# A change to a kernel

A Trainium2 kernel in raw Bass. Each change is traced through the code before it is run; then its result is given, and at the end why.

## The inputs

From the reference program:

~~~python
kernel_name = 'mk_seq_postln_d1_jaxref_r8_d1e1ea'
~~~

The reference program's inputs, by name, type and shape:

~~~text
L0_attn_x: float32 [2, 1024, 256]
L0_attn_wq_w: float32 [256, 256]
L0_attn_wq_b: float32 [256]
L0_attn_wk_w: float32 [64, 256]
L0_attn_wk_b: float32 [64]
L0_attn_wv_w: float32 [64, 256]
L0_attn_wv_b: float32 [64]
L0_attn_cp_w: float32 [256, 256]
L0_attn_cp_b: float32 [256]
L0_ffn_gate_w: float32 [16, 256]
L0_ffn_gate_b: float32 [16]
L0_ffn_w1_shared: float32 [256, 176]
L0_ffn_w2_shared: float32 [176, 256]
L0_ffn_w3_shared: float32 [256, 176]
L0_ffn_w1_routed: float32 [16, 256, 176]
L0_ffn_w2_routed: float32 [16, 176, 256]
L0_ffn_w3_routed: float32 [16, 256, 176]
~~~

## The kernel

This version passes the check below. Parts that the changes do not touch are left out, as marked.

~~~python
from contextlib import ExitStack
import concourse.bass as bass
import numpy as np
from concourse import mybir
F32 = mybir.dt.float32
F32R = mybir.dt.float32r
BF16 = mybir.dt.bfloat16
U16 = mybir.dt.uint16
U32 = mybir.dt.uint32
ALU = mybir.AluOpType
ACT = mybir.ActivationFunctionType
AX_X = mybir.AxisListType.X
P = 128
B, T, C = 2, 1024, 256
NH, G = 16, 4
NKV = NH // G
HD = C // NH
KVW = NKV * HD
KC = C // P
TT = T // P
HALF = 512
NHALF = T // HALF
TH = HALF // P
NE, HID, TOPK = 16, 176, 4
# ... lines 25 to 34 left out
ROWS = len(PAIRS) * HD
MROWS = 2
QROWS = ROWS + MROWS
NSLOT = 3
# ... lines 39 to 45 stand in the diff
REG = B * T + P
META = 3 * TOPK
ROW = C + META
NTILE = 2 * -(-(B * T * TOPK // P + NE) // 2)
# ... lines 50 to 55 left out
NXS, NYS, NSEL, AHEAD = 3, 2, 6, 3
NSCAT = 8
HEADGROUPS = [(b, q, g) for b in range(B) for q in range(NHALF) for g in range(NKV)]
NK = len(HEADGROUPS)
def max_units(q):
    if q:
        return [(i, (h,), c, HALF, c0) for i in range(TH, TT) for h in range(G) for c0, c in ((0, HALF), (HALF, (i + 1) * P - HALF))]
    units = [(0, (0, 1, 2, 3), P, P, 0)] + [(1, (h, h + 1), 2 * P, 2 * P, 0) for h in (0, 2)]
    units += [(i, (h,), (i + 1) * P, HALF, 0) for i in (2, 3) for h in range(G)]
    return units
# ... lines 66 to 75 stand in the diff
def rows_items(b, q):
    items = []
    for s in range(TH + 3):
        for lag, name in ((0, "yT"), (1, "cp"), (2, "ln"), (3, "x1T")):
            if 0 <= s - lag < TH:
# ... lines 81 to 88 stand in the diff
LAND = 2.3
LAND_W = 6.0
def span(kind, item):
    if kind == "xT":
# ... lines 93 to 96 left out
        return 1.8, 0, 0.6
    if kind == "smax":
        q = HEADGROUPS[item[1]][1]
        i, heads, n, _, c0 = max_units(q)[item[2]]
# ... lines 101 to 114 stand in the diff
def weight_units():
    after = {("wA", 0, 3): [("evac", 0)]}
    units = [("wA", 3 * c, min(3 * c + 3, NX)) for c in range(6)]
    units += [("wB", 3 * c, min(3 * c + 3, NX)) for c in range(6)]
    units += [("wU", e) for e in range(10)]
    projected = [("split", B - 1, m, half) for m in range(KC + 1) for half in range(NHALF)] + [("v", B - 1), ("wT", 3)]
    after[("wB", 0, 3)] = projected
    after[("wU", 1)] = [("kload", B - 1, half) for half in range(NHALF)]
    after[("wU", 2)] = [("pv", NK // B - 1, len(exp_steps(1)) - 1)]
    after[("wU", 5)] = [("qload", s) for s in range(NK // 2)]
# ... lines 125 to 134 stand in the diff
        need = []
        if kind == "proj":
            _, b, m, half = item
            need = [("xT", b, KC - 1, half), ("wT", 1)]
            if b:
                need += [("kload", b - 1, half), ("qload", 2 * half), ("qload", 2 * half + 1)]
        elif kind == "v":
            need = [("xT", item[1], KC - 1, NHALF - 1), ("wT", 2)]
        elif kind == "xT" and item[1]:
            need = [("v", item[1] - 1), ("proj", item[1] - 1, KC, 1)]
        elif kind == "split":
            need = [("proj",) + item[1:]]
        elif kind == "kload":
            need = [("split", item[1], 0, item[2])]
            if item[1:] == (0, 0):
                need.append(("split", 0, 1, 0))
        elif kind == "qload":
            s = item[1]
            b, q, g = HEADGROUPS[2 * s]
            need = [("split", b, 1 + g // 2, q)]
            if s >= NSLOT:
                last = 2 * (s - NSLOT) + 1
                need.append(("st", last, len(exp_steps(HEADGROUPS[last][1])) - 1, G - 1))
# ... lines 158 to 163 stand in the diff
                need.append(("mrow", item[1] - 1))
        elif kind == "st":
            _, k, n, h = item
            need = [("mrow", k)]
# ... lines 168 to 170 left out
        elif kind == "pv":
            _, k, n = item
            need = [("st", k, n, G - 1), ("v", HEADGROUPS[k][0])]
            if n == 0 and k:
                need.append(("evac", k - 1))
        elif kind == "evac":
            need = [("pv", item[1], len(exp_steps(HEADGROUPS[item[1]][1])) - 1)]
            if item[1] >= 2:
                need.append(("norm", item[1] - 2))
        elif kind == "norm":
            need = [("evac", item[1])]
# ... lines 182 to 184 left out
        elif kind == "yT":
            _, b, i = item
            need = [("norm", (b * NHALF + i // TH) * NKV + NKV - 1)]
        elif kind == "cp":
            need = [("yT",) + item[1:], ("wT", 3)]
        elif kind == "ln":
            need = [("cp",) + item[1:]]
        elif kind == "x1T":
            need = [("ln",) + item[1:]]
        elif kind == "gate":
            need = [("x1T", item[1], item[2] * TH + TH - 1)]
        elif kind == "route":
            need = [("gate",) + item[1:]]
        elif kind == "rank":
            need = [("route",) + item[1:]]
        elif kind == "list":
            need = [("rank", B - 1, NHALF - 2)]
# ... lines 202 to 204 left out
        if kind in S_KINDS and len(rings["S"]) >= 4:
            at_ = max(at_, rings["S"][-4])
        if kind in T_KINDS and len(rings["T"]) >= 3:
            at_ = max(at_, rings["T"][-3])
        return at_
    def start(item):
        t = ready(item)
# ... lines 212 to 221 stand in the diff
            return max(t, clock["sp"])
        return max(t, clock["pe"])
    def put(item):
        kind = item[0]
        t = start(item)
        pe, act, dve = span(kind, item)
        end = t
# ... lines 229 to 234 left out
        if kind in T_KINDS:
            rings["T"].append(end + HOP)
        if kind in S_KINDS:
            rings["S"].append(end + HOP)
        end += HOP
        if kind in ("split", "cp") or kind == "st" and item[3] == G - 1 and exp_steps(HEADGROUPS[item[1]][1])[item[2]][2]:
            while scatters and max(clock["pool"], scatters[0][0]) + 1.05 <= end + 0.2:
                scatter()
# ... lines 243 to 249 stand in the diff
            clock["sp"] = end = t if item == ("qload", 0) else t + 0.65 * len(PAIRS)
            end += LAND
        elif kind == "mrow":
            clock["sp"] = max(clock["sp"], end) + 0.65
            end = clock["sp"] + LAND - 0.65
        elif kind in ("ln", "gate"):
# ... lines 256 to 261 left out
        at_, item = scatters.pop(0)
        seq.append(item)
        clock["pool"] = max(clock["pool"], at_) + 1.05
    def behind(last):
        busy = clock["pe"]
        if background and (last or clock["sp"] <= busy and len(parts) < 3
# ... lines 268 to 272 left out
            clock["sp"] = max(clock["sp"], clock["pe"]) + (2.6 if u[0] == "wB" else 1.3)
            seq.append(("wload",) + u)
            parts.append((clock["sp"] + LAND_W, u))
        if lows and (last or lows[0][0] <= busy and clock["dve"] <= busy + 0.3):
            u = lows.pop(0)[1]
# ... lines 278 to 285 stand in the diff
                lows.append((clock["act"] + HOP, u))
            else:
                clock["pool"] = max(clock["pool"], clock["act"]) + 1.7
            seq.append(("wsplit",) + u)
        if scatters and (last or max(scatters[0][0], clock["pool"]) <= busy + 1.0):
            scatter()
    exps = [("st", k, n, h) for k, n in STEPS for h in range(G)]
    pvs = [("pv", k, n) for k, n in STEPS]
    loads = []
    for s in range(NK // 2):
        b, q, g = HEADGROUPS[2 * s]
        if g == 0:
            loads.append(("kload", b, q))
# ... lines 299 to 316 stand in the diff
        found = []
        for rank, stream in enumerate(streams):
            if at[rank] == len(stream):
                continue
            item = stream[at[rank]]
            t = start(item)
# ... lines 323 to 329 stand in the diff
                wait = max(wait, 0.3)
            found.append((wait if wait > 0.05 else 0.0, rank))
        return sorted(found)
    def take(rank):
        item = streams[rank][at[rank]]
        at[rank] += 1
        put(item)
        for e, busy in enumerate(span(item[0], item)):
# ... lines 338 to 346 left out
        for item in seq[state[2]:]:
# ... lines 348 to 393 left out
S_NO, T_NO = count(*S_KINDS), count(*T_KINDS)
BEFORE_LATE = {"S": sum(i[0] in S_KINDS for i in SEQ), "T": sum(i[0] in T_KINDS for i in SEQ)}
PV_NO, EVAC_NO = count("pv"), count("evac")
PROJ_NO, CP_NO, LN_NO = count("proj"), count("cp"), count("ln")
SEL_NO = {item: n + 1 for n, item in enumerate(
    i for i in SEQ if i[0] == "st" and i[3] == G - 1 and exp_steps(HEADGROUPS[i[1]][1])[i[2]][2])}
# ... lines 400 to 406 stand in the diff
AORDER = [u for u in WORDER if u[0] != "wB"]
BORDER = [u for u in WORDER if u[0] == "wB"]
def attention_moe(nc, x, wq_w, wq_b, wk_w, wk_b, wv_w, wv_b, cp_w, cp_b, gate_w, gate_b,
                  w1_shared, w2_shared, w3_shared, w1_routed, w2_routed, w3_routed,
                  rot_q, rot_k, expert_of, iota_e, out):
# ... lines 412 to 414 left out
    with ctx:
        def sem(name):
            return ctx.enter_context(nc.semaphore(name))
# ... lines 418 to 420 left out
        def sb(name, shape, dt=F32):
            width = 2 if dt is BF16 else 4
            size = -(-int(np.prod(shape[1:])) * width // 32) * 32
            t = nc.alloc_sbuf_tensor_at(name, shape, dt, offset=place[0])
            place[0] += size
            assert place[0] <= TOP, name
            return t
        ident = sb("ident", [P, P])
        ident_b = sb("ident_b", [P, P], BF16)
        mask_b = sb("mask_b", [P, P], BF16)
        tri_b = sb("tri_b", [P, P], BF16)
        ones_b = sb("ones_b", [P, P], BF16)
        eps_pow = sb("eps_pow", [P, TH])
# ... lines 434 to 437 left out
        gb_b = sb("gb_b", [P, NE])
        iota_b = sb("iota_b", [P, NE])
        regb = sb("regb", [P, NE])
        m128 = sb("m128", [P, NE])
        one16 = sb("one16", [P, NE])
        base = sb("base", [P, NE])
# ... lines 444 to 464 left out
        MX = sb("MX", [P, 2, G, TH])
        M2 = sb("M2", [P, MROWS, G * TH], BF16)
        MT = sb("MT", [MROWS * G * TH, P], BF16)
        st1 = sb("st1", [P, 6])
# ... lines 469 to 474 stand in the diff
        st2 = sb("st2", [P, 2, 6])
        mv2 = sb("mv2", [P, NSHP, 2, 2])
        ve2 = sb("ve2", [P, NSHP, 2])
# ... lines 478 to 494 left out
        weights = place[0]
        wB = sb("wB", [P, NX, C], F32R)
# ... lines 497 to 509 left out
        wq_n = sb("wq_n", [P, KC, C])
        wk_n = sb("wk_n", [KVW, C])
# ... lines 512 to 514 left out
        rq = sb("rq", [P, KC, P])
        rk = sb("rk", [KVW, KVW])
        bq_n = sb("bq_n", [P, KC])
        bk_n = sb("bk_n", [KVW, 1])
# ... lines 519 to 524 left out
        xT = sb("xT", [P, KC, T])
        rest = sb("rest", [P, NREST, HALF])
        kp = sb("kp", [KVW, 3, T], BF16)
        KS = [sb("KS0", [QROWS, NKV, T], BF16)]
        V = [sb("V0", [P, TT, NKV, 2 * HD])]
# ... lines 530 to 537 left out
        O = sb("O", [P, 2, HALF])
        yT = sb("yT", [P, 2, KC, P])
# ... lines 540 to 543 left out
        x1T = sb("x1T", [P, KC, HALF])
# ... lines 545 to 553 left out
        psY = pb("psY", [P, 2, HALF], F32, moe)
        moe.close()
        att = ExitStack()
        psS = pb("psS", [P, 4, HALF], F32, att)
# ... lines 558 to 569 stand in the diff
        s_T = sem("s_T")
        s_Tfree = sem("s_Tfree")
        s_part1 = sem("s_part1")
        s_part2 = sem("s_part2")
        s_part3 = sem("s_part3")
        s_kload = [[sem(f"s_kload{b}_{h}") for h in range(NHALF)] for b in range(B)]
        s_qload = [sem(f"s_qload{i}") for i in range(NSLOT)]
        s_m2 = sem("s_m2")
        s_mrow = sem("s_mrow")
        s_res = sem("s_res")
        s_diag = sem("s_diag")
        s_pv = sem("s_pv")
# ... lines 582 to 587 stand in the diff
        s_slot = sem("s_slot")
        s_scat = [sem(f"s_scat{i}") for i in range(GROUPS)]
        s_dve = sem("s_dve")
# ... lines 591 to 630 left out
        x1 = x1row[:, :, 0:C]
        ID, WT, DT = slice(C, C + TOPK), slice(C + TOPK, C + 2 * TOPK), slice(C + 2 * TOPK, ROW)
        def tile_of(b, i):
            return b * TT + i
# ... lines 635 to 648 left out
        @block.sync
        def _(sp):
            def xload(b, half):
                t0 = b * T + half * HALF
# ... lines 653 to 670 stand in the diff
            def queries_part(s, part):
                b, q, g = HEADGROUPS[2 * s]
                m = g // 2
                sp.wait_ge((s_part1, s_part2, s_part3)[part], PROJ_NO[("proj", b, 1 + m, q)])
# ... lines 675 to 678 left out
            def load_weights(u):
# ... lines 680 to 688 left out
                if u[0] == "wA":
                    parts = [(wA_raw[:, :, 1, :], slice(0, KA))]
                else:
                    parts = [(wB_raw[0:KB, :, :], slice(KA, HID)), (wB_raw[KB2:KB2 + KB, :, :], slice(KA, HID))]
# ... lines 693 to 715 left out
            def run(item):
# ... lines 717 to 723 left out
                elif kind == "qload":
                    s = item[1]
                    if s >= NSLOT:
                        last = 2 * (s - NSLOT) + 1
                        sp.wait_ge(s_T, T_NO[("st", last, len(exp_steps(HEADGROUPS[last][1])) - 1, G - 1)])
# ... lines 729 to 733 left out
                        xload(1, 1)
                    if s == 3:
                        sp.wait_ge(s_const, CONSTS)
                        sp.dma_start(xs_dram[NE * REG:NE * REG + NE * P, :].rearrange("(m p) c -> p m c", p=P),
# ... lines 738 to 744 stand in the diff
                elif kind == "wload":
                    freed(item[1:])
                    load_weights(item[1:])
            for item in SEQ:
# ... lines 749 to 752 left out
            sp.wait_ge(s_S, S_NO[LASTCP])
            for u in LASTU[4:]:
                load_weights(u)
            def pads(e0):
                if e0 == 0:
                    sp.wait_ge(s_bi, 1)
                _, rows = nc.values_load_multi_w_load_instructions(
# ... lines 760 to 763 left out
            sp.wait_ge(s_S, S_NO[LASTGATE])
            sp.wait_ge(s_Sfree, S_NO[("list", 0)])
# ... lines 766 to 768 left out
            for n in range(NRP):
# ... lines 770 to 773 left out
                if n % 2 == 0:
                    _, rows = nc.values_load_multi_w_load_instructions(
# ... lines 776 to 797 left out
        def _(pool):
            chain = [0]
            def link(ins):
                chain[0] += 1
                ins.then_inc(s_pool, 1)
                pool.wait_ge(s_pool, chain[0])
            for m in (ident, ident_b, mask_b, padrow):
                nc.gpsimd.memset(m[:, :], 0.0).then_inc(s_const, 1)
            for m in (tri_b, ones_b):
                nc.gpsimd.memset(m[:, :], 1.0).then_inc(s_const, 1)
            pool.wait_ge(s_const, 6)
            for m in (ident, ident_b):
                nc.gpsimd.affine_select(out=m[:, :], in_=m[:, :], compare_op=ALU.not_equal, fill=1.0, base=0,
                                        pattern=[[-1, P]], channel_multiplier=1).then_inc(s_const, 1)
            nc.gpsimd.affine_select(out=mask_b[:, :], in_=mask_b[:, :], compare_op=ALU.is_ge, fill=NEG, base=0,
                                    pattern=[[-1, P]], channel_multiplier=1).then_inc(s_const, 1)
            nc.gpsimd.affine_select(out=tri_b[:, :], in_=tri_b[:, :], compare_op=ALU.is_ge, fill=0.0, base=-1,
                                    pattern=[[1, P]], channel_multiplier=-1).then_inc(s_const, 1)
            nc.gpsimd.memset(eps_pow[:, :], -0.5).then_inc(s_const, 1)
            nc.gpsimd.memset(padrow[:, ID], -1.0).then_inc(s_const, 1)
            pool.dma_start(cp_n[:, :, :], cp_w.rearrange("(m p) c -> p m c", p=P)).then_inc(s_wload2, 16)
            pool.dma_start(cpb_b[:, :], cp_b.partition_broadcast(P)).then_inc(s_wload2, 16)
            pool.dma_start(gb_b[:, :], gate_b.partition_broadcast(P)).then_inc(s_wload2, 16)
            pool.dma_start(iota_b[:, :], iota_e.partition_broadcast(P)).then_inc(s_wload2, 16)
            nc.gpsimd.iota(x1row[:, :, DT], pattern=[[P * TOPK, NT], [1, TOPK]], base=-FAR, channel_multiplier=TOPK,
                           allow_small_or_imprecise_dtypes=True).then_inc(s_const, 1)
            nc.gpsimd.iota(jcol[:, :], pattern=[[0, 1]], base=0, channel_multiplier=1,
# ... lines 825 to 830 stand in the diff
                if n == 0:
                    pool.wait_ge(s_slot, h + 1)
                    pool.wait_ge(s_const, CONSTS)
# ... lines 834 to 837 left out
            def run(item):
                kind = item[0]
                if kind == "split":
                    _, b, m, half = item
                    n = PROJ_NO[("proj", b, m, half)] - 1
                    rows = KVW if m == 0 else P
                    part = (kp if m == 0 else qp[:, m - 1, :, :])[:, :, half * HALF:(half + 1) * HALF]
                    pool.wait_ge(s_part2, n + 1)
                    nc.gpsimd.tensor_tensor(part[:, 2, :], rest[0:rows, n % NREST, :], part[:, 1, :], ALU.subtract).then_inc(s_part3, 1)
                elif kind == "norm":
                    b, i = divmod(item[1], NHALF * NKV)
                    if item[1] == 0:
                        pool.wait_ge(s_wload2, 16 * WLOADS2)
                    if i == 0:
                        pool.wait_ge(s_T, T_NO[("xT", b, KC - 1, NHALF - 1)])
                    row = x1[:, tile_of(b, i), :]
                    nc.gpsimd.tensor_tensor(row, row, cpb_b[:, :], ALU.add).then_inc(s_res, 1)
                elif item in SEL_NO:
                    _, k, n, _ = item
                    pool.wait_ge(s_Tfree, T_NO[item])
                    blk = prob[:, (PV_NO[("pv", k, n)] - 1) % NPROB, :, 0:P]
                    nc.gpsimd.affine_select(out=blk, in_=blk, compare_op=ALU.is_ge, fill=0.0, base=0,
                                            pattern=[[0, G], [1, P]], channel_multiplier=-1).then_inc(s_diag, 1)
# ... lines 861 to 867 stand in the diff
                    nc.gpsimd.memset(wB_raw[:, :, :], 0.0).then_inc(s_wzero, 1)
                elif kind == "wsplit":
                    u = item[1:]
                    if u[0] == "wB":
# ... lines 872 to 874 left out
                    nc.gpsimd.tensor_tensor(lo, raw, hi.bitcast(F32), ALU.subtract).then_inc(s_wlo, 1)
# ... lines 876 to 883 left out
            def choose(n):
# ... lines 885 to 893 left out
                nc.gpsimd.tensor_scalar(dst[:, j, :], prs[:, j, :, 1, 0], float(FAR), None, ALU.add).then_inc(s_sel, 1)
# ... lines 895 to 905 left out
            for n in range(NRP):
# ... lines 907 to 909 left out
                if NSCAT + n < TH * TOPK:
                    scatter_rows(B - 1, NHALF - 1, NSCAT + n)
            for n in range(NSHP):
                pool.wait_ge(s_var2, n + 1)
# ... lines 914 to 922 stand in the diff
                kind = item[0]
                if kind in T_KINDS:
                    ps = psR2 if item in LATE else psT[:, (T_NO[item] - 1) % 3, :]
                if kind == "st":
# ... lines 927 to 931 left out
                    act.wait_ge(s_T, T_NO[item])
                    nc.scalar.activation(prob[:, step % NPROB, h, 0:HALF - c0], ps[:, 0:HALF - c0], ACT.Exp).then_inc(s_Tfree, 1)
                elif kind == "evac":
                    k = item[1]
                    if k >= 2:
                        act.wait_ge(s_S, S_NO[("norm", k - 2)])
                    act.wait_ge(s_pv, PV_NO[("pv", k, len(exp_steps(HEADGROUPS[k][1])) - 1)])
                    nc.scalar.copy(O[:, k % 2, :], psO[:, :]).then_inc(s_evac, 1)
                elif kind == "wT":
                    act.wait_ge(s_T, T_NO[item])
                    if item[1] == 0:
                        nc.scalar.copy(wqT[:, :, :], ps.rearrange("p (k o) -> p k o", k=KC)).then_inc(s_Tfree, 1)
# ... lines 944 to 961 left out
                elif kind == "proj":
                    _, b, m, half = item
                    rows = KVW if m == 0 else P
                    part = (kp if m == 0 else qp[:, m - 1, :, :])[:, :, half * HALF:(half + 1) * HALF]
                    bias = bk[:, 0:1] if m == 0 else bq[:, m - 1:m]
# ... lines 967 to 972 left out
                    act.wait_ge(s_S, S_NO[item])
                    nc.scalar.activation(part[:, 0, :], psS[0:rows, (S_NO[item] - 1) % 4, 0:HALF], ACT.Identity,
                                         bias=bias).then_inc(s_part1, 1)
                elif kind == "split":
                    _, b, m, half = item
                    n = PROJ_NO[("proj", b, m, half)] - 1
                    rows = KVW if m == 0 else P
                    part = (kp if m == 0 else qp[:, m - 1, :, :])[:, :, half * HALF:(half + 1) * HALF]
                    act.wait_ge(s_Sfree, S_NO[("proj", b, m, half)])
                    nc.scalar.copy(part[:, 1, :], rest[0:rows, n % NREST, :]).then_inc(s_part2, 1)
# ... lines 983 to 988 stand in the diff
                    if h and i % TH == 0:
                        act.wait_ge(s_S, S_NO[("gate",) + divmod(h - 1, NHALF)])
                    act.wait_ge(s_T, T_NO[item])
                    nc.scalar.copy(x1T[:, :, (i % TH) * P:(i % TH + 1) * P],
                                   ps[:, 0:C].rearrange("p (k t) -> p k t", k=KC)).then_inc(s_Tfree, 1)
                elif kind == "route":
                    _, b, q = item
                    act.wait_ge(s_Sfree, S_NO[("gate", b, q)])
                    nc.scalar.activation(lg[:, :, :], lg[:, :, :], ACT.Tanh, scale=0.5).then_inc(s_th, 1)
                elif kind == "wsplit":
                    u = item[1:]
                    act.wait_ge(s_w[u], 16 * loads_of(u))
                    if u[0] == "wB":
# ... lines 1002 to 1004 left out
                        nc.scalar.copy(wB[0:KB2, u[1]:u[2], :], wB_raw[0:KB2, u[1]:u[2], :]).then_inc(s_whi, 1)
                    else:
                        hi, lo, raw = weight_part(u)
                        nc.scalar.copy(hi, raw).then_inc(s_whi, 1)
# ... lines 1009 to 1036 left out
            def scaled(m):
# ... lines 1038 to 1044 left out
                nc.scalar.activation(ys[:, n % NYS, 0, :], psY[:, 0, 0:C], ACT.Identity,
                                     scale=prs[:, n % NSEL, 0, 0, 0:1]).then_inc(s_y0, 1)
            act.wait_ge(s_pv, len(PV_NO))
            for i in range(-2, NPAIR + 2):
# ... lines 1049 to 1062 left out
                for u in LAST_AT.get(i, ()):
                    act.wait_ge(s_w[u], 32)
                    hi, lo, raw = weight_part(u)
                    nc.scalar.copy(hi, raw).then_inc(s_whi2, 1)
            for n in range(NSHP):
                act.wait_ge(s_shift, n + 1)
                for t in range(2):
                    row = x1[:, 2 * n + t, :]
                    nc.scalar.activation(row, sum_bank(n) if t else row, ACT.Identity, scale=rs2[:, n, t:t + 1],
                                         bias=sh2[:, n, t:t + 1]).then_inc(s_norm2, 1)
        @block.vector
        def _(dve):
            chain = [0]
            def link(ins):
# ... lines 1077 to 1092 stand in the diff
                    dve.wait_ge(s_S, S_NO[item])
# ... lines 1094 to 1099 stand in the diff
                    rows = KVW if m == 0 else P
                    part = (kp if m == 0 else qp[:, m - 1, :, :])[:, :, half * HALF:(half + 1) * HALF]
                    bias = bk[:, 0:1] if m == 0 else bq[:, m - 1:m]
# ... lines 1103 to 1105 left out
                    nc.vector.scalar_tensor_tensor(out=rest[0:rows, n % NREST, :], in0=ps[0:rows, 0:HALF], scalar=bias,
                                                   in1=part[:, 0, :], op0=ALU.add, op1=ALU.subtract).then_inc(s_Sfree, 1)
                elif kind == "v":
                    b = item[1]
                    nc.vector.tensor_tensor(V[b][:, :, :, 0:HD], ps[:, 0:HALF].rearrange("p (i v d) -> p i v d", i=TT, v=NKV),
                                            bv_b[:, :].rearrange("p (v d) -> p v d", v=NKV).unsqueeze(1)
                                            .to_broadcast([P, TT, NKV, HD]), ALU.add).then_inc(s_Sfree, 1)
                elif kind == "smax":
# ... lines 1114 to 1119 left out
                    nc.vector.tensor_reduce(out=MX[:, c0 // HALF, heads[0]:heads[-1] + 1, i - TH * q], in_=src, op=ALU.max,
                                            axis=AX_X).then_inc(s_Sfree, 1)
                    if n == len(max_units(q)) - 1:
                        dve.wait_ge(s_Sfree, S_NO[item])
                        mx = MX[:, 0, :, :].rearrange("p h i -> p (h i)")
                        if q:
                            link(nc.vector.tensor_tensor(mx, mx, MX[:, 1, :, :].rearrange("p h i -> p (h i)"), ALU.max))
# ... lines 1127 to 1137 stand in the diff
                    if g == 0 and k >= 2 * NKV:
                        dve.wait_ge(s_T, T_NO[("yT", b - 1, q * TH + TH - 1)])
                    if k:
                        dve.wait_ge(s_Sfree, S_NO[("norm", k - 1)])
# ... lines 1142 to 1144 left out
                    nc.vector.tensor_tensor(y[q][:, :, g * KVW:(g + 1) * KVW].rearrange("p i (h d) -> p i h d", h=G),
                                            ps[:, :, :, 0:HD], rc4.to_broadcast([P, TH, G, HD]), ALU.mult).then_inc(s_Sfree, 1)
                elif kind == "cp":
                    _, b, i = item
                    n = CP_NO[item] - 1
                    if n >= 3:
                        dve.wait_ge(s_x1, n - 2)
                    dve.wait_ge(s_res, b * TT + i + 1)
                    nc.vector.tensor_tensor(r[:, n % 3, :], ps[:, 0:C], x1[:, tile_of(b, i), :], ALU.add).then_inc(s_Sfree, 1)
                    dve.wait_ge(s_Sfree, S_NO[item])
# ... lines 1155 to 1166 stand in the diff
                    _, b, q = item
                    h = b * NHALF + q
                    t0 = tile_of(b, q * TH)
                    tiles = slice(t0, t0 + TH)
# ... lines 1171 to 1326 left out
            def token_sums(n):
# ... lines 1328 to 1339 left out
                nc.vector.tensor_scalar(ve2[:, n, :], mv2[:, n, :, 1], EPS, None, ALU.add).then_inc(s_var2, 1)
            def shifts(n):
                dve.wait_ge(s_rstd2, n + 1)
                nc.vector.scalar_tensor_tensor(out=sh2[:, n, :], in0=mv2[:, n, :, 0], scalar=-1.0, in1=rs2[:, n, :],
                                               op0=ALU.mult, op1=ALU.mult).then_inc(s_shift, 1)
# ... lines 1345 to 1348 left out
                if n:
                    shifts(n - 1)
            shifts(NSHP - 1)
# ... lines 1352 to 1358 stand in the diff
                    ps = psR if kind in S_KINDS else psR2
                    if kind in S_KINDS:
                        pe.wait_ge(s_Sfree, S_NO[item] - 1)
                    else:
                        pe.wait_ge(s_Tfree, T_NO[item] - 1)
                elif kind in S_KINDS:
                    if S_NO[item] > 4:
                        pe.wait_ge(s_Sfree, S_NO[item] - 4)
                    ps = psS[:, (S_NO[item] - 1) % 4, :]
                elif kind in T_KINDS:
                    if T_NO[item] > 3:
                        pe.wait_ge(s_Tfree, T_NO[item] - 3)
                    ps = psT[:, (T_NO[item] - 1) % 3, :]
                if kind == "st":
# ... lines 1373 to 1375 left out
                    if (n, h) == (0, 0):
                        pe.wait_ge(s_mrow, 16 * (k + 1))
                    mm(ps[:, 0:HALF - c0], KS[b][:, g, j * P:(j + 1) * P],
                       QS[:, QAT[(k // 2) % NSLOT], g % 2 * G + h, c0:HALF], start=True, stop=True).then_inc(s_T, 1)
                elif kind == "pv":
# ... lines 1381 to 1385 left out
                    st = ("st", k, n, G - 1)
# ... lines 1387 to 1395 left out
                elif kind == "smax":
# ... lines 1397 to 1404 left out
                    for e, h in enumerate(heads):
# ... lines 1406 to 1408 left out
                        if masked:
                            d = e * dist + cols - P
                            last = mm(ps[:, d:d + P], ident_b[:, :], mask_b[:, :], start=False, stop=True)
                    last.then_inc(s_S, 1)
# ... lines 1413 to 1419 stand in the diff
                    for i in range(TH):
                        last = nc.tensor.transpose(ps[:, i * P:(i + 1) * P], O[:, k % 2, i * P:(i + 1) * P], ident[:, :])
                    last.then_inc(s_S, 1)
# ... lines 1423 to 1434 stand in the diff
                            mm(ps[:, o + m:o + m + 1], rq[:, m, :], bq_n[:, m:m + 1], start=True, stop=True)
                        last = mm(ps[0:KVW, o + KC:o + KC + 1], rk[:, :], bk_n[:, :], start=True, stop=True)
                    elif item[1] == 2:
                        pe.wait_ge(s_wload1, 16 * WLOADS1)
# ... lines 1439 to 1442 left out
                    else:
                        pe.wait_ge(s_wload2, 16 * WLOADS2)
# ... lines 1445 to 1448 left out
                    last.then_inc(s_T, 1)
                elif kind == "xT":
                    _, b, k, half = item
                    pe.wait_ge(s_x[b][half], 16)
                    for i in range(TH):
                        last = nc.tensor.transpose(ps[:, i * P:(i + 1) * P],
                                                   x1[:, tile_of(b, half * TH + i), k * P:(k + 1) * P], ident[:, :])
                    last.then_inc(s_T, 1)
                elif kind == "proj":
                    _, b, m, half = item
                    rows = KVW if m == 0 else P
                    wT = wkT if m == 0 else wqT[:, :, (m - 1) * P:m * P]
                    pe.wait_ge(s_Tfree, T_NO[("xT", b, KC - 1, half)])
                    for k in range(KC):
                        last = mm(ps[0:rows, 0:HALF], wT[:, k, :],
                                  xT[:, k, half * HALF:(half + 1) * HALF], start=(k == 0), stop=(k == KC - 1))
                    last.then_inc(s_S, 1)
                elif kind == "v":
                    pe.wait_ge(s_Tfree, T_NO[("xT", item[1], KC - 1, NHALF - 1)])
                    if item[1] == 0:
                        pe.wait_ge(s_Tfree, T_NO[("wT", 2)])
# ... lines 1470 to 1473 left out
                    last.then_inc(s_S, 1)
                elif kind == "yT":
                    _, b, i = item
                    k = (b * NHALF + i // TH) * NKV + NKV - 1
                    pe.wait_ge(s_Sfree, S_NO[("norm", k)])
                    for k in range(KC):
                        last = nc.tensor.transpose(ps[:, k * P:(k + 1) * P], y[i // TH][:, i % TH, k * P:(k + 1) * P], ident[:, :])
                    last.then_inc(s_T, 1)
                elif kind == "cp":
                    _, b, i = item
                    pe.wait_ge(s_Tfree, max(T_NO[("yT", b, i)], T_NO[("wT", 3)]))
# ... lines 1485 to 1541 left out
            def up(m):
# ... lines 1543 to 1561 left out
                for t in range(2):
                    e = expert(m, t)
                    parts = [(a, k, n) for a, n in ((xh, 0), (xh, 1), (xl, 0)) for k in range(KC)]
# ... lines 1565 to 1616 left out
    half = HD // 2
# ... lines 1618 to 1632 left out
def kernel(**inputs):
# ... lines 1634 to 1639 left out
    for name, a in [(n, _np.ascontiguousarray(inputs[n])) for n in _INS] + shape_constants():
# ... lines 1641 to 1643 left out
        args.append(nc.dram_tensor(f"in_{name}_dram", a.shape, _mybir.dt.from_np(a.dtype), kind="ExternalInput").ap())
    args.append(nc.dram_tensor("out_0_dram", (B * T, C), _mybir.dt.float32, kind="ExternalOutput").ap())
# ... lines 1646 to 1648 left out
~~~

## The check

Each version is built for the chip and then run in the instruction-level simulator with its race detector on. The run must end, and the outputs must be finite and agree with the reference within bounds. A version can fail by a data race, a semaphore race, a deadlock, NaN or inf, wrong values, a read of memory that it has not written, or a refusal by the build. The simulator fills memory that was never written with NaN and refuses most reads of bytes that still belong to an earlier tile.

## Change 1, to the kernel above

~~~diff
--- before.py
+++ after.py
@@ -39,7 +39,8 @@
 NPROB = 3
 assert NHALF * NKV == TT
 NREST = 4
-WLOADS, WLOADS1, WLOADS2 = 7, 3, 4
+WLOADQ, WLOADK, WLOADS1, WLOADS2 = 2, 4, 3, 4
+WARM = 9
 NT = B * TT
 NX = NE + 1
 KA, KB, KB2 = P, HID - P, 64
@@ -66,10 +67,9 @@
 def exp_steps(q):
     return [(j, max(0, P * (j - TH * q)), j >= TH * q) for j in range(TH * (q + 1))]
 def first_items(b):
-    items = [("xT", b, k, 0) for k in range(KC)] + [("proj", b, 0, 0), ("proj", b, 1, 0)]
-    items += [("xT", b, k, 1) for k in range(KC)]
-    if b == 0:
-        items = [("wT", 0), ("wT", 1)] + items + [("wT", 2)]
+    weights = [("wT", 0), ("wT", 1)] if b == 0 else []
+    items = [("xT", b, k, 0) for k in range(KC)] + weights + [("proj", b, 0, 0), ("proj", b, 1, 0)]
+    items += [("xT", b, k, 1) for k in range(KC)] + ([("wT", 2)] if b == 0 else [])
     return items + [("v", b), ("proj", b, 2, 0)]
 def later_items(b):
     return [("proj", b, m, 1) for m in range(KC + 1)] + ([("wT", 3)] if b == 0 else [])
@@ -81,8 +81,8 @@
                 items.append((name, b, q * TH + s - lag))
     items += [("gate", b, q), ("route", b, q), ("rank", b, q)]
     return items + ([("list", 0)] if (b, q) == (B - 1, NHALF - 2) else [])
-S_KINDS = ("proj", "v", "smax", "mrow", "norm", "cp", "gate", "rank", "list")
-T_KINDS = ("wT", "xT", "st", "yT", "x1T")
+S_KINDS = ("proj", "v", "smax", "norm", "cp", "gate", "rank", "list")
+T_KINDS = ("wT", "xT", "st", "mrow", "yT", "x1T")
 STEPS = [(k, n) for k, (_, q, _) in enumerate(HEADGROUPS) for n in range(len(exp_steps(q)))]
 STEP_NO = {s: n for n, s in enumerate(STEPS)}
 HOP = 0.2
@@ -101,14 +101,14 @@
         extra = 0.7 if item[2] == len(max_units(q)) - 1 else 0
         return len(heads) * (n / 2400 + (0.062 if c0 + n == (i + 1) * P else 0.009)), 0, (len(heads) * n + 65) / 960 + extra
     if kind == "mrow":
-        return 0.15, 0, 0.3
+        return 0.15, 0.17, 0
     if kind in ("st", "pv"):
         n = HALF - exp_steps(HEADGROUPS[item[1]][1])[item[2]][1]
         return (n / 2400 + 0.003, n / 1200 + 0.05, 0) if kind == "st" else (n / 600 + 0.145, 0, 0)
     if kind == "rank":
         return 0.5, 0, 1.6 if item[1:] != (B - 1, NHALF - 2) else 5.6
-    return {"wT": (1.5, 0.7, 0), "split": (0, 0.51, 0), "evac": (0, 0.48, 0), "norm": (0.44, 0, 0.65), "yT": (0.22, 0.27, 0),
-            "cp": (0.86, 0, 1.2), "ln": (0, 0, 0.35), "x1T": (0.22, 0.27, 0), "gate": (1.76, 0, 0.25),
+    return {"wT": (1.0, 0.6, 0), "split": (0, 0.51, 0), "evac": (0, 0.48, 0), "norm": (0.44, 0, 0.65), "yT": (0.22, 0.27, 0),
+            "cp": (0.86, 0, 1.2), "ln": (0, 0.36, 0), "x1T": (0.22, 0.27, 0), "gate": (1.76, 0, 0.25),
             "route": (0, 0.26, 3.4), "list": (0.25, 0, 0.75), "kload": (0, 0, 0), "qload": (0, 0, 0)}[kind]
 def last_exp(k):
     return ("st", k, len(exp_steps(HEADGROUPS[k][1])) - 1, G - 1)
@@ -125,10 +125,10 @@
     after[("wU", 7)] = [("pv", 11, len(exp_steps(HEADGROUPS[11][1])) - 1)]
     after[("wU", 9)] = [("pv", 13, len(exp_steps(HEADGROUPS[13][1])) - 1)]
     return [(u, after.get(u, [])) for u in units]
-def plan(pace=6.0, far=4.0, slack=0.2, width=3):
+def plan(pace=4.0, far=3.0, slack=0.2, width=4):
     seq, done = [], {}
     background, parts, lows, scatters = weight_units(), [], [], []
-    clock = {"pe": 8.0, "act": 8.0, "dve": 10.0, "sp": 8.0, "pool": 8.0}
+    clock = {"pe": 5.5, "act": 6.0, "dve": 5.0, "sp": 4.0, "pool": 10.0}
     rings = {"T": [], "S": []}
     def ready(item):
         kind = item[0]
@@ -158,6 +158,8 @@
         elif kind == "smax":
             b, q, _ = HEADGROUPS[item[1]]
             need = [("kload", b, q), ("qload", item[1] // 2)]
+            if item[1] and item[2] == len(max_units(q)) - 1:
+                need.append(("mrow", item[1] - 1))
         elif kind == "mrow":
             need = [("smax", item[1], len(max_units(HEADGROUPS[item[1]][1])) - 1)]
             if item[1]:
@@ -212,10 +214,8 @@
         if t is None:
             return None
         kind = item[0]
-        if kind in ("split", "evac"):
+        if kind in ("split", "evac", "ln"):
             return max(t, clock["act"])
-        if kind == "ln":
-            return max(t, clock["dve"])
         if kind == "route":
             return max(t, clock["dve"] - 0.4)
         if kind in ("kload", "qload"):
@@ -243,7 +243,7 @@
         if kind == "split":
             clock["pool"] = end = max(clock["pool"], end) + 1.2
         elif kind == "cp":
-            clock["pool"] = end = max(clock["pool"], end) + 0.65
+            clock["pool"] = end = max(clock["pool"], end) + 1.0
         elif kind == "st" and item[3] == G - 1 and exp_steps(HEADGROUPS[item[1]][1])[item[2]][2]:
             clock["pool"] = end = max(clock["pool"], end) + 0.75
         elif kind in ("kload", "qload"):
@@ -278,8 +278,8 @@
             clock["dve"] = max(clock["dve"], busy) + 1.43
             seq.append(("wlow",) + u)
         if parts and not (parts[0][1][0] == "wB" and lows) and (
-                last or parts[0][0] <= busy and clock["act"] <= busy + 0.3
-                and (parts[0][1][0] == "wB" or clock["pool"] <= busy)):
+                last or parts[0][0] <= busy and clock["act"] <= busy + 1.2
+                and (parts[0][1][0] == "wB" or clock["pool"] <= busy + 0.8)):
             u = parts.pop(0)[1]
             clock["act"] = max(clock["act"], busy) + (1.6 if u[0] == "wB" else 0.8)
             if u[0] == "wB":
@@ -299,18 +299,17 @@
         loads.append(("qload", s))
     ahead = first_items(0)
     for k in range(NK):
-        if k == 2:
-            ahead += later_items(0)
-        ahead += [("smax", k, n) for n in range(len(max_units(HEADGROUPS[k][1])))] + [("mrow", k)]
-    prep = first_items(1) + later_items(1)
+        ahead += [("smax", k, n) for n in range(len(max_units(HEADGROUPS[k][1])))]
+    prep = later_items(0) + first_items(1) + later_items(1)
     splits = [("split",) + i[1:] for i in ahead + prep if i[0] == "proj"]
     evacs = [("evac", k) for k in range(NK)]
+    mrows = [("mrow", k) for k in range(NK)]
     norms, rows = [], []
     for k, (b, q, g) in enumerate(HEADGROUPS):
         norms.append(("norm", k))
         if g == NKV - 1:
             rows += rows_items(b, q) if k < NK - 1 else []
-    streams = [splits, loads, evacs, ahead, pvs, norms, rows, prep, exps]
+    streams = [splits, loads, evacs, mrows, ahead, pvs, norms, rows, prep, exps]
     at = [0] * len(streams)
     left = [sum(span(i[0], i)[e] for stream in streams for i in stream) for e in range(3)]
     def choices():
@@ -323,7 +322,7 @@
             if t is None:
                 continue
             wait = max(0.0, t - clock["pe"])
-            for engine, kinds in (("act", ("split", "evac")), ("dve", ("ln", "route"))):
+            for engine, kinds in (("act", ("split", "evac", "ln")), ("dve", ("route",))):
                 if item[0] in kinds:
                     wait = max(0.0, ready(item) - max(clock[engine], clock["pe"]))
             if stream is ahead and at[-1] < len(exps) and clock["dve"] - clock["pe"] > pace:
@@ -400,7 +399,8 @@
 LASTCP, LASTGATE = ("cp", B - 1, TT - 1), ("gate", B - 1, NHALF - 1)
 LAST_AT = {0: LASTU[0:2], 1: LASTU[2:4], 3: LASTU[4:6], 4: LASTU[6:]}
 BASE, TOP = 16512, 229344
-CONSTS = 15
+CONSTS, MASKS = 15, 10
+ONES_PAIR = 1.00194549560546875
 QAT = (1, 2, 0)
 BOUNDED = "counted on the chip from 16 experts and 80 tiles"
 WORDER = [i[1:] for i in SEQ if i[0] == "wsplit"]
@@ -469,6 +469,7 @@
         mv1 = sb("mv1", [P, 3, 2])
         ve1 = sb("ve1", [P, 3, 1])
         rs1 = sb("rs1", [P, 3, 1])
+        sh1 = sb("sh1", [P, 3, 1])
         eqs = sb("eqs", [P, NSEL, 2, TOPK])
         prs = sb("prs", [P, NSEL, 2, 2, TOPK])
         dst = sb("dst", [P, NSEL, 2], U32)
@@ -558,12 +559,13 @@
         psT = pb("psT", [P, 3, HALF], F32, att)
         psO = pb("psO", [P, HALF], F32, att)
         att.close()
-        s_wload = sem("s_wload")
+        s_wq = sem("s_wq")
+        s_wk = sem("s_wk")
         s_wload1 = sem("s_wload1")
         s_const = sem("s_const")
         s_wload2 = sem("s_wload2")
         s_bias = sem("s_bias")
-        s_ones = sem("s_ones")
+        s_ones = [sem(f"s_ones{b}") for b in range(B)]
         s_x = [[sem(f"s_xload{b}_{h}") for h in range(NHALF)] for b in range(B)]
         s_S = sem("s_S")
         s_Sfree = sem("s_Sfree")
@@ -582,6 +584,7 @@
         s_evac = sem("s_evac")
         s_var = sem("s_var")
         s_rstd = sem("s_rstd")
+        s_rs1 = sem("s_rs1")
         s_x1 = sem("s_x1")
         s_th = sem("s_th")
         s_pick = sem("s_pick")
@@ -653,18 +656,16 @@
                 i0 = b * TT + half * TH
                 sp.dma_start(x1[:, i0:i0 + TH, :],
                              x[t0:t0 + HALF, :].rearrange("(i p) c -> p i c", p=P)).then_inc(s_x[b][half], 16)
-            sp.dma_start(wq_n[:, :, :], wq_w.rearrange("(m p) c -> p m c", p=P)).then_inc(s_wload, 16)
-            sp.dma_start(rq[:, :, :], rot_q.rearrange("(m p) c -> p m c", p=P)).then_inc(s_wload, 16)
             xload(0, 0)
-            for m in range(KC):
-                sp.dma_start(bq_n[:, m:m + 1], wq_b[m * P:(m + 1) * P].rearrange("(p a) -> p a", a=1)).then_inc(s_wload, 16)
+            sp.dma_start(wq_n[:, :, :], wq_w.rearrange("(m p) c -> p m c", p=P)).then_inc(s_wq, 16)
+            sp.dma_start(rq[:, :, :], rot_q.rearrange("(m p) c -> p m c", p=P)).then_inc(s_wq, 16)
             xload(0, 1)
             sp.dma_start(wv_n[:, :], wv_w).then_inc(s_wload1, 16)
             def keys_part(b, half, part):
                 c = slice(half * HALF, (half + 1) * HALF)
                 sp.wait_ge((s_part1, s_part2, s_part3)[part], PROJ_NO[("proj", b, 0, half)])
                 if (part, half) == (0, 0):
-                    sp.wait_ge(s_ones, b + 1)
+                    sp.wait_ge(s_ones[b], 2)
                 for a, pair in enumerate(PAIRS):
                     if pair[1] == part:
                         sp.dma_start(KS[b][a * HD:(a + 1) * HD, :, c], kp[:, part, c]).then_inc(s_kload[b][half], 16)
@@ -738,7 +739,7 @@
                                      padrow[:, :].unsqueeze(1).to_broadcast([P, NE, ROW])).then_inc(s_pad, 16)
                 elif kind == "mrow":
                     k = item[1]
-                    sp.wait_ge(s_Sfree, S_NO[item])
+                    sp.wait_ge(s_Tfree, T_NO[item])
                     g = HEADGROUPS[k][2]
                     sp.dma_start(QS[ROWS:QROWS, QAT[(k // 2) % NSLOT], g % 2 * G:(g % 2 + 1) * G, :]
                                  .rearrange("s h (i t) -> s (h i) t", t=P), MT[:, :]).then_inc(s_mrow, 16)
@@ -825,6 +826,8 @@
                            allow_small_or_imprecise_dtypes=True).then_inc(s_const, 1)
             nc.gpsimd.iota(j128[:, :], pattern=[[0, 1]], base=0, channel_multiplier=P,
                            allow_small_or_imprecise_dtypes=True).then_inc(s_const, 1)
+            nc.gpsimd.memset(KS[1][:, :, :].bitcast(F32), ONES_PAIR).then_inc(s_ones[1], 1)
+            nc.gpsimd.memset(V[1][:, :, :, HD:2 * HD], 1.0).then_inc(s_ones[1], 1)
             def scatter_rows(b, q, n):
                 h = b * NHALF + q
                 i, k = divmod(n, TOPK)
@@ -861,7 +864,10 @@
                 elif kind == "cp":
                     n = CP_NO[item] - 1
                     pool.wait_ge(s_var, n + 1)
-                    nc.gpsimd.tensor_tensor(rs1[:, n % 3, :], ve1[:, n % 3, :], eps_pow[:, 0:1], ALU.pow).then_inc(s_rstd, 1)
+                    nc.gpsimd.tensor_tensor(rs1[:, n % 3, :], ve1[:, n % 3, :], eps_pow[:, 0:1], ALU.pow).then_inc(s_rs1, 1)
+                    pool.wait_ge(s_rs1, n + 1)
+                    nc.gpsimd.tensor_scalar(sh1[:, n % 3, :], mv1[:, n % 3, 0:1], rs1[:, n % 3, 0:1], -1.0,
+                                            ALU.mult, ALU.mult).then_inc(s_rstd, 1)
                 elif kind == "wzero":
                     pool.wait_ge(s_part3, len(PROJ_NO))
                     pool.wait_ge(s_Sfree, max(S_NO[("v", B - 1)], S_NO[("proj", B - 1, KC, 1)]))
@@ -914,9 +920,10 @@
                 nc.gpsimd.tensor_tensor(rs2[:, n, :], ve2[:, n, :], eps_pow[:, 0:2], ALU.pow).then_inc(s_rstd2, 1)
         @block.scalar
         def _(act):
-            act.dma_start(wk_n[:, :], wk_w).then_inc(s_wload, 16)
-            act.dma_start(rk[:, :], rot_k).then_inc(s_wload, 16)
-            act.dma_start(bk_n[:, :], wk_b.rearrange("(p a) -> p a", a=1)).then_inc(s_wload, 16)
+            act.dma_start(bq_n[:, :], wq_b.rearrange("(m p) -> p m", p=P)).then_inc(s_wk, 16)
+            act.dma_start(bk_n[:, :], wk_b.rearrange("(p a) -> p a", a=1)).then_inc(s_wk, 16)
+            act.dma_start(wk_n[:, :], wk_w).then_inc(s_wk, 16)
+            act.dma_start(rk[:, :], rot_k).then_inc(s_wk, 16)
             act.dma_start(gw_n[:, :], gate_w).then_inc(s_wload1, 16)
             act.dma_start(bv_b[:, :], wv_b.partition_broadcast(P)).then_inc(s_wload1, 16)
             def run(item):
@@ -983,6 +990,18 @@
                 elif kind == "yT":
                     act.wait_ge(s_T, T_NO[item])
                     nc.scalar.copy(yT[:, item[2] % 2, :, :], ps[:, 0:C].rearrange("p (k t) -> p k t", k=KC)).then_inc(s_Tfree, 1)
+                elif kind == "ln":
+                    _, b, i = item
+                    n = LN_NO[item] - 1
+                    act.wait_ge(s_rstd, n + 1)
+                    nc.scalar.activation(x1[:, tile_of(b, i), :], r[:, n % 3, :], ACT.Identity, scale=rs1[:, n % 3, 0:1],
+                                         bias=sh1[:, n % 3, 0:1]).then_inc(s_x1, 1)
+                elif kind == "mrow":
+                    k = item[1]
+                    if k:
+                        act.wait_ge(s_mrow, 16 * k)
+                    act.wait_ge(s_T, T_NO[item])
+                    nc.scalar.copy(MT[:, :], ps[0:MROWS * G * TH, :].bitcast(BF16)[:, 0:P]).then_inc(s_Tfree, 1)
                 elif kind == "x1T":
                     _, b, i = item
                     h = b * NHALF + i // TH
@@ -1077,16 +1096,10 @@
                 chain[0] += 1
                 ins.then_inc(s_dve, 1)
                 dve.wait_ge(s_dve, chain[0])
-            for b in range(B):
-                nc.vector.memset(KS[b][:, :, :], 1.0).then_inc(s_ones, 1)
-                link(nc.vector.memset(V[b][:, :, :, HD:2 * HD], 1.0))
+            nc.vector.memset(KS[0][:, :, :].bitcast(F32), ONES_PAIR).then_inc(s_ones[0], 1)
+            nc.vector.memset(V[0][:, :, :, HD:2 * HD], 1.0).then_inc(s_ones[0], 1)
             nc.vector.memset(one16[:, :], 1.0)
             nc.vector.memset(nu[:, :], 0.0)
-            dve.wait_ge(s_wload2, 16 * WLOADS2)
-            nc.vector.tensor_scalar(m128[:, :], iota_b[:, :], float(P), None, ALU.mult)
-            nc.vector.tensor_scalar(base[:, :], iota_b[:, :], float(REG), None, ALU.mult)
-            nc.vector.tensor_scalar(regb[:, :], iota_b[:, :], float(REG), None, ALU.mult)
-            link(nc.vector.tensor_scalar(gb_b[:, :], gb_b[:, :], 0.5, None, ALU.add))
             def run(item):
                 kind = item[0]
                 if kind in S_KINDS:
@@ -1094,6 +1107,14 @@
                     ps = psR if item in LATE else psS[:, (S_NO[item] - 1) % 4, :]
                 if item == ("v", 0):
                     dve.wait_ge(s_wload1, 16 * WLOADS1)
+                    dve.wait_ge(s_ones[0], 2)
+                    dve.wait_ge(s_wload2, 16 * WLOADS2)
+                    nc.vector.tensor_scalar(m128[:, :], iota_b[:, :], float(P), None, ALU.mult)
+                    nc.vector.tensor_scalar(base[:, :], iota_b[:, :], float(REG), None, ALU.mult)
+                    nc.vector.tensor_scalar(regb[:, :], iota_b[:, :], float(REG), None, ALU.mult)
+                    link(nc.vector.tensor_scalar(gb_b[:, :], gb_b[:, :], 0.5, None, ALU.add))
+                elif item == ("v", 1):
+                    dve.wait_ge(s_ones[1], 2)
                 if kind == "proj":
                     _, b, m, half = item
                     n = PROJ_NO[item] - 1
@@ -1127,11 +1148,6 @@
                         link(nc.vector.tensor_scalar(M2[:, 0, :], mx, -1.0, None, ALU.mult))
                         nc.vector.scalar_tensor_tensor(out=M2[:, 1, :], in0=mx, scalar=-1.0, in1=M2[:, 0, :],
                                                        op0=ALU.mult, op1=ALU.subtract).then_inc(s_m2, 1)
-                elif kind == "mrow":
-                    k = item[1]
-                    if k:
-                        dve.wait_ge(s_mrow, 16 * k)
-                    nc.vector.tensor_copy(MT[:, :], ps[0:MROWS * G * TH, :].bitcast(BF16)[:, 0:P]).then_inc(s_Sfree, 1)
                 elif kind == "norm":
                     k = item[1]
                     b, q, g = HEADGROUPS[k]
@@ -1155,12 +1171,6 @@
                     link(nc.vector.bn_stats(st1[:, :], r[:, n % 3, :]))
                     link(nc.vector.bn_aggr(mv1[:, n % 3, :], st1[:, :]))
                     nc.vector.tensor_scalar(ve1[:, n % 3, :], mv1[:, n % 3, 1:2], EPS, None, ALU.add).then_inc(s_var, 1)
-                elif kind == "ln":
-                    _, b, i = item
-                    n = LN_NO[item] - 1
-                    dve.wait_ge(s_rstd, n + 1)
-                    nc.vector.tensor_scalar(x1[:, tile_of(b, i), :], r[:, n % 3, :], mv1[:, n % 3, 0:1], rs1[:, n % 3, 0:1],
-                                            ALU.subtract, ALU.mult).then_inc(s_x1, 1)
                 elif kind == "gate":
                     nc.vector.tensor_copy(lg[:, :, :], ps[:, 0:TH * NE].rearrange("p (i e) -> p i e", i=TH)).then_inc(s_Sfree, 1)
                 elif kind == "route":
@@ -1352,7 +1362,10 @@
         @block.tensor
         def _(pe):
             mm = nc.tensor.matmul
-            pe.wait_ge(s_const, CONSTS)
+            pe.wait_ge(s_const, 6)
+            for n in range(WARM):
+                mm(psS[:, 0, :], ones_b[:, :], ones_b[:, :].unsqueeze(1).to_broadcast([P, HALF // P, P]), start=True, stop=True)
+            pe.wait_ge(s_const, MASKS)
             def run(item):
                 kind = item[0]
                 if item in LATE and kind in S_KINDS + T_KINDS:
@@ -1413,7 +1426,7 @@
                 elif kind == "mrow":
                     pe.wait_ge(s_m2, item[1] + 1)
                     nc.tensor.transpose(ps[0:MROWS * G * TH, :].bitcast(BF16)[:, 0:P], M2[:, :, :].rearrange("p s r -> p (s r)"),
-                                        ident_b[:, :]).then_inc(s_S, 1)
+                                        ident_b[:, :]).then_inc(s_T, 1)
                 elif kind == "norm":
                     k = item[1]
                     pe.wait_ge(s_evac, k + 1)
@@ -1423,12 +1436,13 @@
                 elif kind == "wT":
                     o = KC * KVW
                     if item[1] == 0:
-                        pe.wait_ge(s_wload, 16 * WLOADS)
+                        pe.wait_ge(s_wq, 16 * WLOADQ)
                         for k in range(KC):
                             for m in range(KC):
                                 last = mm(ps[:, k * C + m * P:k * C + (m + 1) * P], wq_n[:, m, k * P:(k + 1) * P],
                                           rq[:, m, :], start=True, stop=True)
                     elif item[1] == 1:
+                        pe.wait_ge(s_wk, 16 * WLOADK)
                         for k in range(KC):
                             mm(ps[:, k * KVW:(k + 1) * KVW], wk_n[:, k * P:(k + 1) * P], rk[:, :], start=True, stop=True)
                         for m in range(KC):
~~~

### Trace

1. Hunks in order.
- Counters: WLOADQ 2, WLOADK 4, WARM 9.
- `first_items`: xT half 0 now stands before wT 0 and wT 1.
- mrow moves from S_KINDS to T_KINDS, so from psS to psT. Spans, clocks and pace change.
- Planner: the last smax of k needs mrow k-1; ln counts on act; mrows form their own stream.
- MASKS 10, ONES_PAIR, and buffer sh1 of 12 bytes.
- Semaphores s_wq, s_wk, s_ones[2], s_rs1.
- sp: x is loaded first and the bias loads leave. `s_ones[b]` is awaited at 2, and mrow is awaited on s_Tfree.
- pool: KS[1] and V[1] ones, and sh1 after rs1.
- act: four s_wk loads, plus the ln and mrow bodies.
- dve: KS[0] and V[0] ones. The constant block moves under v 0, and mrow and ln are removed.
- pe: warm matmuls, MASKS, the mrow increment, and split weight waits.

2. s_const. Six memsets give 6: ident, ident_b, mask_b, padrow, tri_b, ones_b. Four affine_selects give 10. eps_pow, padrow ID and three iotas give 15. The warm matmuls read only ones_b, which is complete at 6. ident, ident_b, mask_b and tri_b are complete at 10. All increments come from one engine, in order. MASKS agrees.

3. Warm matmuls. The output `psS[:, 0, :]` is 512 fp32, one bank, and the moving operand is 4 x 128 bf16. The first S item also uses slot (1-1)%4 = 0. The Trainium skill (TensorE) says matmuls start and complete in program order, so the later start=True write lands last, and no reader sees psS before s_S reaches 1. No conflict here.

4. Weight semaphores. sp loads wq_n and rq, so s_wq reaches 32 = 16*WLOADQ. act loads bq_n, bk_n, wk_n and rk, so s_wk reaches 64 = 16*WLOADK. wT 0 reads wq_n and rq after s_wq. wT 1 reads wk_n, rk, bq_n and bk_n after s_wk, with rq already covered. The totals are full sums of DMAs, not partial counts.

5. T numbering at the start. `ahead` begins xT(0,0,0), xT(0,1,0), wT0, wT1, proj(0,0,0), proj(0,1,0), xT(0,0,1), xT(0,1,1), wT2. Nothing else of T kind can be ready: st needs mrow, mrow needs smax, and smax needs kload. The numbers are therefore xT 1 and 2, wT0 = 3, wT1 = 4, then xT 5 and 6. Before the change wT0 and wT1 were 1 and 2, and the xT pair was 3 and 4.

6. Does proj(0,0,0) still wait for its weights? PE runs:
- T1, T2 and T3 take no ring wait.
- T4 (wT1) waits s_Tfree >= 1.
- proj has S_NO 1, so no ring wait. Its body is printed whole: `pe.wait_ge(s_Tfree, T_NO[("xT", b, KC - 1, half)])`, that is s_Tfree >= 2.

It then reads `wT[:, k, :]` with wT = wkT. The act queue writes wkT when it evacuates wT1, after `act.wait_ge(s_T, 4)`, and that evacuation is what brings s_Tfree to 4. A value of 2 says only that the two xT copies are done. Formerly the xT number was 4, above wT1's 2, so the same wait covered the weights. Now it does not.

7. Might another wait cover it? The planner's `need = [..., ("wT", 1)]` orders SEQ and the modelled time but emits no semaphore wait. wT2 has an explicit wait under v, and wT3 has one in cp's `max(...)`, but none names wT1 or wT0 for proj. proj(0,1,0) reads wqT from T3's evacuation and also waits only for 2. The PE stream has just issued wT1's matmuls, and act cannot begin the copy before they finish, so proj normally reads wkT before it is written. The lines between the plan and T_NO are left out, but the printed streams give this order.

8. mrow on T. PE increments s_T, act copies MT and increments s_Tfree, and sp waits `s_Tfree, T_NO[item]`. The rewrite of MT at k waits s_mrow 16k. The M2 rewrite by dve at k+1 used to follow dve's own mrow copy. Now the last smax of k+1 follows mrow k in SEQ, dve waits its s_S, and PE completes in order. The new `need` line closes this.

9. LayerNorm. rs1 is followed by s_rs1 n+1 and then sh1 = mv1 * rs1 * -1. act waits s_rstd n+1 and computes rs1*r + sh1, equal to the old (r-mean)*rs1. The slot of n-3 is reused only after `s_x1, n - 2`. That holds.

10. Ones. s_ones[0] gets two dve increments and s_ones[1] gets two pool increments. Both are awaited in full by sp, and by dve at v. The one16 and nu writes keep their place. The moved block reads iota_b and gb_b after s_wload2 at 64, and its users (route, rank) come later. Where KS[1] and V[1] lie is left out.

11. The bits of ONES_PAIR. bf16 1.0 is 0x3F80, so a pair needs the fp32 word 0x3F803F80, which is 1 + 16256/8388608 = 1 + 127/65536 = 1.0019378662109375. The code has 1.00194549560546875 = 1 + 127.5/65536, mantissa 16320 = 0x3FC0. The word is 0x3F803FC0: low half 0x3FC0 = 1.5, high half 1.0. Even keys therefore carry 1.5 in the rows of KS that multiply the two -max rows of QS, while odd keys carry 1.0. Softmax would then weight even keys by an extra exp(-0.5*max). That is a second fault, one of values, and it appears only at the outputs.

12. Weighing. The unordered pair, act's write of wkT (and of wqT) against PE's read in the first projections, comes at the very start. It exists on every schedule, since no semaphore joins the two. Its symptom could also be a refused read of unwritten weights, but the race detector has an unordered read and write of the same SBUF bytes. The wrong constant would give finite wrong values later if the run got that far. The forecast is a data race on wkT.

Verdict before the run: it fails with a data race (chance of passing: 3 in 100).

### Result

The version was refused by the build.

~~~text
ValueError: Your last dimension for in_L0_attn_wq_b_dram ap.ap=[[1, 128], [128, 2]] isn't contiguous! This results in O(n) DMAs for 1 element each. Fix or silence with `dma_start(..., allow_slow_non_contiguous=True)` or `with nc.allow_non_contiguous_dma(reason=...)`, which add [1, 1] padding
  line 1660, in kernel: attention_moe(nc, *args)
  line 921, in attention_moe: @block.scalar
  line 923, in _: act.dma_start(bq_n[:, :], wq_b.rearrange("(m p) -> p m", p=P)).then_inc(s_wk, 16)
~~~

## Trying a fix

The build refuses `act.dma_start(bq_n[:, :], ...)`. Of source `ap=[[1, 128], [128, 2]]`, `[1, 128]` is p and `[128, 2]` is m: the last dimension steps 128 elements, so every element is its own transfer. The rearrange "(m p) -> p m", which replaced sp's per-column loads, set it off. A repair needs contiguous sources; one load per column on act keeps the queue change and makes WLOADK 5. Steps 6 and 11 found two more faults: proj awaits 2 on s_Tfree while wkT needs 4, and ONES_PAIR puts 1.5 in one half. PE's wait for CONSTS also covered `eps_pow`, the eleventh count, for pool's `pow`; MASKS, 10, does not. A wait at pool's first norm restores that, and s_res carries it to dve.

~~~diff
--- before.py
+++ after.py
@@ -40,5 +40,5 @@
 assert NHALF * NKV == TT
 NREST = 4
-WLOADQ, WLOADK, WLOADS1, WLOADS2 = 2, 4, 3, 4
+WLOADQ, WLOADK, WLOADS1, WLOADS2 = 2, 5, 3, 4
 WARM = 9
 NT = B * TT
@@ -401,5 +401,5 @@
 BASE, TOP = 16512, 229344
 CONSTS, MASKS = 15, 10
-ONES_PAIR = 1.00194549560546875
+ONES_PAIR = 1.0019378662109375
 QAT = (1, 2, 0)
 BOUNDED = "counted on the chip from 16 experts and 80 tiles"
@@ -852,4 +852,5 @@
                     if item[1] == 0:
                         pool.wait_ge(s_wload2, 16 * WLOADS2)
+                        pool.wait_ge(s_const, CONSTS)
                     if i == 0:
                         pool.wait_ge(s_T, T_NO[("xT", b, KC - 1, NHALF - 1)])
@@ -921,5 +922,6 @@
         @block.scalar
         def _(act):
-            act.dma_start(bq_n[:, :], wq_b.rearrange("(m p) -> p m", p=P)).then_inc(s_wk, 16)
+            for m in range(KC):
+                act.dma_start(bq_n[:, m:m + 1], wq_b[m * P:(m + 1) * P].rearrange("(p a) -> p a", a=1)).then_inc(s_wk, 16)
             act.dma_start(bk_n[:, :], wk_b.rearrange("(p a) -> p a", a=1)).then_inc(s_wk, 16)
             act.dma_start(wk_n[:, :], wk_w).then_inc(s_wk, 16)
@@ -1473,5 +1475,5 @@
                     rows = KVW if m == 0 else P
                     wT = wkT if m == 0 else wqT[:, :, (m - 1) * P:m * P]
-                    pe.wait_ge(s_Tfree, T_NO[("xT", b, KC - 1, half)])
+                    pe.wait_ge(s_Tfree, max(T_NO[("xT", b, KC - 1, half)], T_NO[("wT", 1)]))
                     for k in range(KC):
                         last = mm(ps[0:rows, 0:HALF], wT[:, k, :],
~~~

Each bias column now has a unit-step source, as in the passing kernel. Two columns plus bk_n, wk_n and rk make five loads, so 80 on s_wk is reachable. Act's evacuations of T1 to T4 need no projection, so the longer proj wait cannot block. The word 0x3F803F80 holds two ones. Still untested are the broadcast operand of the warm matmuls, the new item order and the left-out placements, so a further fault may show. Chance of passing: 70 in 100.

The patched version passed the check.

The run confirms that the patched version passes; it was not run on a chip. The patch cures the refusal and gives up the merged bias load. Contiguous sources were not the only repair, as the try says: the message also offers an explicit allowance. Nor does the patch make the transfers larger: each column's view ends in a dimension of one element, so each bias value is still moved by a descriptor of its own. The build accepts that form, which the passing kernel used. It mends the proj wait and `ONES_PAIR` too, but no run tested these alone. The added wait for `CONSTS` may be more order than needed: that nothing else covers `eps_pow` is a guess at left-out lines, and sp's own wait at `s == 3` may already help.

## Why change 1 failed

The rule is the builder's, known from its message: here, the last dimension of this DMA's source must be contiguous unless slow access is explicitly allowed. The Trainium skill (DMA: Bandwidth & Descriptors) gives the reason: a strided last dimension lowers to one descriptor per element. Before the change, the slice per column, `wq_b[m * P:(m + 1) * P]`, protected these lines, because each column had a unit-step source.

On a chip. The build refuses this version, so no program exists and nothing reaches a chip.

The trace in hindsight. Step 4 stopped short. Its sum is right, but it counted "act loads bq_n, bk_n, wk_n and rk, so s_wk reaches 64 = 16*WLOADK" without working out the source pattern of the merged load. The removed loop in the same diff, with one slice per column, was the hint.

Step 12 ranked a race first, but the build comes before any simulated race. The race of steps 6 and 7 still follows from the printed wait, though it was not run: the projection's wait is met at 2, before wT 1 is evacuated at 4. The patched version waits for the larger of the two numbers.

Step 2 checked `MASKS` only against what PE reads. It did not ask what PE's old wait for `CONSTS` had ordered for the other engines, such as the writes of `eps_pow` and of the iotas. The left-out lines may cover that gap.

Step 11's arithmetic holds on a recount: mantissa 0x3FC0 makes the low half 1.5. The patched version has 1.0019378662109375, with 0x3F80 in both halves. The effect of the old constant on the outputs was not run.

To carry over. When a change merges several DMAs into one through a rearranged DRAM view, write out the [step, count] pairs of the view and check that the last dimension of more than one element has step 1, or that the slow copy is explicitly allowed, before counting the semaphore. Do this build check before ranking any race.
